# A change to a kernel

A Trainium2 kernel in raw Bass. Each change is traced through the code before it is run; then its result is given, and at the end why.

## The inputs

From the reference program:

~~~python
kernel_name = 'mk_xattn_ffn_d2_seqx_r8_4cc5ed'
~~~

The reference program's inputs, by name, type and shape:

~~~text
x: float32 [32, 128, 128]
ctx_1024: float32 [32, 128, 128]
mask_BxSxS2_ik1: int32 [32, 128, 128]
L0_xattn_Wq: float32 [128, 128]
L0_xattn_Wk: float32 [128, 128]
L0_xattn_Wv: float32 [128, 128]
L0_xattn_Wo: float32 [128, 128]
L0_ffn_W1: float32 [512, 128]
L0_ffn_b1: float32 [512]
L0_ffn_W2: float32 [128, 512]
L0_ffn_b2: float32 [128]
L1_xattn_Wq: float32 [128, 128]
L1_xattn_bq: float32 [128]
L1_xattn_Wk: float32 [32, 128]
L1_xattn_bk: float32 [32]
L1_xattn_Wv: float32 [32, 128]
L1_xattn_bv: float32 [32]
L1_xattn_Wo: float32 [128, 128]
L1_xattn_bo: float32 [128]
L1_xattn_ln_g: float32 [128]
L1_xattn_ln_b: float32 [128]
L1_ffn_wg_red: float32 [16, 128]
L1_ffn_wg: float32 [8, 16]
L1_ffn_w1: float32 [8, 128, 512]
L1_ffn_b1: float32 [8, 512]
L1_ffn_w2: float32 [8, 512, 128]
L1_ffn_b2: float32 [8, 128]
~~~

## The kernel

This version passes the check below. Parts that the changes do not touch are left out, as marked.

~~~python
from contextlib import ExitStack
import numpy as np
import concourse.bass as bass
from concourse import mybir
ALU = mybir.AluOpType
ACT = mybir.ActivationFunctionType
AX = mybir.AxisListType
F32 = mybir.dt.float32
BF16 = mybir.dt.bfloat16
F16 = mybir.dt.float16
I32 = mybir.dt.int32
B, S, D = 32, 128, 128
HEADS, DK = 16, 8
KV1 = 4
FF = 512
FC = FF // 128
EXPERTS, GATE = 8, 16
QUARTERS = 4
HQ = HEADS // QUARTERS
PAIR = 2 * S
PAIRS = B // 2
BODY = 6
AHEAD = 8
START = -4
EARLY = 6
NB = (B - AHEAD) // BODY
# ... lines 27 to 34 stand in the diff
SCALE = float(1.0 / np.sqrt(np.float32(DK)))
MASKED = -float(2.0 ** 100)
LN_EPS = 1e-5
RW = 2 * D + 4
SCORE_AT, TOKEN_AT = 2 * D, 2 * D + 1
TOKENS = B * S
# ... lines 41 to 43 left out
TURNS = 3
BIG_ROUND = 12582912.0
def build(nc, a, out):
    ctx = ExitStack()
    with ctx:
        def sb(name, shape, dt=F32):
            return ctx.enter_context(nc.sbuf_tensor(name, shape, dt))
        sems = {}
        def sem(name):
            if name not in sems:
                sems[name] = ctx.enter_context(nc.semaphore(name))
# ... lines 55 to 63 stand in the diff
        HEADED = bank[5][:, 0:HEADS * HALF]
        QK = bank[6]
        OUTT, OUTP = bank[7][:, 0:128], bank[7][:, 128:256]
        XR = sb("XR", [128, B, RW])
        X = XR[:, :, D:2 * D]
        eye = sb("eye", [128, 128])
        eyeb = sb("eyeb", [128, 128], BF16)
        ones = sb("ones", [128, 128])
        warm = sb("warm", [128, 1])
        negI = sb("negI", [128, 128], BF16)
        upper = sb("upper", [128, 128], BF16)
        cosT = sb("cosT", [128, 128])
        sinT = sb("sinT", [128, 128])
# ... lines 77 to 95 left out
        mask = sb("mask", [128, BODY, 128], BF16)
# ... lines 97 to 101 left out
        xnT = sb("xnT", [128, PAIR])
        shift = sb("shift", [128, 2])
        rotA = [sb(f"rotA{i}", [128, PAIR]) for i in range(2)]
        rotB = [sb(f"rotB{i}", [128, PAIR]) for i in range(2)]
# ... lines 106 to 118 stand in the diff
        onorm = sb("onorm", [128, 128])
        ostat = sb("ostat", [128, 6])
# ... lines 121 to 128 left out
        fxnT = sb("fxnT", [128, 2, PAIR])
        hT = sb("hT", [128, 2, FC, PAIR])
        qred = sb("qred", [128, 2])
        qgam = sb("qgam", [128, 2])
        def carve(tile, *widths):
            flat = tile[:].rearrange("p h s -> p (h s)").bitcast(F32)
# ... lines 135 to 149 stand in the diff
        wgn = sb("wgn", [EXPERTS, 3])
        wgs = sb("wgs", [EXPERTS, 2, GATE])
# ... lines 152 to 155 left out
        spent = P32[:].rearrange("p c n -> p (c n)")
# ... lines 157 to 161 left out
        sums = sb("sums", [128, B // 4, EXPERTS], BF16)
        order = sb("order", [128, B])
        sloti = sb("sloti", [128, B], I32)
# ... lines 165 to 170 stand in the diff
        base = sb("base", [1, BLOCKS], I32)
        ends = sb("ends", [1, EXPERTS], I32)
        expert = sb("expert", [1, BLOCKS], I32)
        before = sb("before", [128, 128], BF16)
        onesb = sb("onesb", [128, 128], BF16)
        rows_d = nc.dram_tensor("expert_rows", [(EXPERTS + 1) * REGION, RW], F32, kind="Internal").ap()
        xd = a["x"].rearrange("b s d -> s b d")
        maskd = a["mask"].rearrange("b q k -> q b k")
        ctxd = a["ctxT"]
# ... lines 180 to 186 stand in the diff
            (W1Q[:], a["W1Q"]), (W1K[:], a["W1K"]), (W1V[:], a["W1V"]), (W1O[:], a["W1O"]),
            (cols[:, 0:4], a["cols"]),
# ... lines 189 to 197 left out
            (M1[:], a["M1"].rearrange("e p n -> p e n")),
            (M2[:], a["M2"].rearrange("e (c p) n -> p e c n", p=128)),
# ... lines 200 to 205 stand in the diff
            step(t, t % BODY)
        def run_early(step, p):
            if isinstance(p, int) and p >= PAIRS - EARLY:
                run(step, p - (PAIRS - EARLY) - AHEAD)
        def body_loop(eng, step, first=-AHEAD):
            for t in range(first, BODY):
# ... lines 212 to 226 left out
        def is_batch(t):
            return not isinstance(t, int) or 0 <= t < B
# ... lines 229 to 232 left out
        def turn(k):
            return k // 2 % 3
        def turns(k):
            return body["i"] + k // BODY + 1
# ... lines 237 to 249 left out
        def _(sp):
# ... lines 251 to 256 left out
            def attention(L):
                T0, P0 = L * B, L * PAIRS
                n_kv = (HEADS, KV1)[L]
                def known(value):
                    return value if isinstance(value, int) else sp.snap(value)
                def load_ctx(k):
                    p, b = pair(k), turn(k)
                    if is_pair(p):
                        read, column = known(p + P0 - 2), known(p * PAIR)
                        sp.wait_ge(sem("v_projected"), count(read))
                        sp.dma_start(ctxT[b][:], ctxd[:, bass.ds(column, PAIR)]).then_inc(sem(f"ctx_loaded{L}{b}"), 16)
                def load_adj(k):
                    p, b = pair(k), turn(k)
                    if is_pair(p):
                        made, row = known(p - 2), known(p * 2)
                        sp.wait_ge(sem("mask_made"), count(made))
                        sp.dma_start(adj[b][:], maskd[:, bass.ds(row, 2), :]).then_inc(sem(f"adj_loaded{b}"), 16)
# ... lines 274 to 297 stand in the diff
                        stack_q(j + 4)
                    else:
# ... lines 300 to 306 left out
            for t in range(-AHEAD, START):
                run(step, t)
                if t == -AHEAD + 1:
                    for dst, src in other_loads:
                        sp.dma_start(dst, src).then_inc(sem("weights_loaded"), 16)
# ... lines 312 to 317 stand in the diff
            sp.wait_ge(sem("zeros_set"), 1)
            sp.dma_start(rows_d[0:DUMMIES * 128, 0:2 * D].rearrange("(n p) w -> p n w", p=128),
                         zero.unsqueeze(1).broadcast_to([128, DUMMIES, 2 * D])).then_inc(sem("rows_blank"), 16)
            sp.dma_start(rows_d[0:DUMMIES * 128, 2 * D:RW], a["tails"][0:DUMMIES * 128]).then_inc(sem("rows_blank"), 16)
            sp.dma_start(blank[:, :, 2 * D:RW], a["tails"][DUMMIES * 128:].rearrange("(e p) w -> p e w", p=128)
                         ).then_inc(sem("tails_loaded"), 16)
            body_loop(sp, attention(1))
            sp.wait_ge(sem("tails_loaded"), 16)
            sp.wait_ge(sem("ends_ready"), 1)
            for e in range(EXPERTS):
                row = sp.value_load(ends[0:1, e:e + 1], min_val=0, max_val=(EXPERTS + 1) * REGION - 128)
                sp.dma_start(rows_d[bass.ds(row, 128), :], blank[:, e, :]).then_inc(sem("rows_blank"), 16)
# ... lines 330 to 342 left out
            rows = {}
# ... lines 344 to 354 left out
        def _(pe):
# ... lines 356 to 364 left out
            def attention(L):
                T0, P0 = L * B, L * PAIRS
                n_kv = (HEADS, KV1)[L]
                m = n_kv * DK
                NORM = (2, 4)[L]
                WQ, WK, WV, WO = ((W0[:, 0, :], W0[:, 2, :], W0[:, 4, :], W0[:, 5, :]) if L == 0 else
                                  (W1Q[:], W1K[:], W1V[:], W1O[:]))
                def xn_transposes(k, t):
                    p = pair(k)
                    if is_pair(p):
# ... lines 375 to 377 left out
                        for b in range(2):
                            mm = nc.tensor.transpose(XNT[:, b * S:(b + 1) * S], xn[:, b, :], eye[:])
                        mm.then_inc(sem("xn_transposed"), 1)
                def project_q(k, half):
                    p = pair(k)
                    if is_pair(p) and half <= 1 - L:
# ... lines 384 to 389 left out
                        mm = nc.tensor.matmul(QK[:, half * PAIR:(half + 1) * PAIR], W0[:, 1, :] if half else WQ, xnT[:],
# ... lines 391 to 393 left out
                def project_k(k, half):
                    p, b = pair(k), turn(k)
                    if is_pair(p) and half <= 1 - L:
# ... lines 397 to 402 left out
                        mm = nc.tensor.matmul(QK[0:m, half * PAIR:(half + 1) * PAIR], W0[:, 3, :] if half else WK, ctxT[b][:],
                                              start=True, stop=True)
                        if half == 1 - L:
                            mm.then_inc(sem("k_projected"), 1)
                def project_v(k, t):
                    p, b = pair(k), turn(k)
                    if is_pair(p):
# ... lines 410 to 412 left out
                        headed_seen(t - 1)
                        for h in range(2):
# ... lines 415 to 480 stand in the diff
                        pe.wait_ge(sem("outs_ready"), t + T0 + 1)
                        headed_seen(t - 1)
                        if k % 2 == 0:
                            pe.wait_ge(sem("v_ready"), pairs_before(pair(k + 4)) + P0 + 1)
                        else:
                            pe.wait_ge(sem("xnT_ready"), pairs_before(pair(k + 7)) + P0 + 1)
                        for n in range(2):
                            mm = nc.tensor.transpose(HEADED[:, n * 128:(n + 1) * 128], outs[:, n, :], eye[:])
                        mm.then_inc(sem("headed"), 1)
                def max_transpose(t):
                    pe.wait_ge(sem("attn_added"), count((t + T0) - 3))
# ... lines 492 to 498 stand in the diff
                        if L == 0:
                            pe.wait_ge(sem("out_norm0"), 2 * t + 2)
                        else:
                            pe.wait_ge(sem("out_centred"), t + 1)
                        pe.wait_ge(sem("outT_ready"), count(t + T0))
                        nc.tensor.transpose(OUTT, (onorm if L == 0 else oln)[:], eye[:]).then_inc(sem("out_transposed"), 1)
                def out_project(t):
                    if is_batch(t):
                        if is_batch(t + 3):
                            pe.wait_ge(sem("negmaxT_ready"), t + T0 + 4)
                        pe.wait_ge(sem("outT_ready"), t + T0 + 1)
                        mm = nc.tensor.matmul(OUTP, oT[:], WO, start=True, stop=True)
                        mm.then_inc(sem("out_projected"), 1)
                def project(j, half):
                    if j % 2 == 0:
                        project_q(j + 6, half)
                    else:
# ... lines 516 to 535 stand in the diff
                        xn_transposes(j + 7, t)
                    out_project(t - 2)
                return step
            def ffn(early):
                def transposes(p, b):
                    if is_pair(p):
                        pe.wait_ge(sem("f_xn_ready"), 2 * p + 2)
                        pe.wait_ge(sem("f_xnT_ready"), count(p - 1))
                        for h in range(2):
                            mm = nc.tensor.transpose(bank[b][:, h * S:(h + 1) * S], fxn[:, b, h, :], eye[:])
                        mm.then_inc(sem("f_transposed"), 1)
                def up(p, b):
                    if is_pair(p):
                        pe.wait_ge(sem("f_xnT_ready"), p + 1)
                        for c in range(FC):
                            if c % 2 == 0:
                                pe.wait_ge(sem("f_relu"), count(FC * (p - 1) + c + 2))
                            mm = nc.tensor.matmul(bank[2 + c // 2][:, c % 2 * PAIR:(c % 2 + 1) * PAIR], F1[:, c * 128:(c + 1) * 128],
# ... lines 554 to 556 left out
                def down(p, b):
                    pe.wait_ge(sem("f_relu"), FC * (p + 1))
                    for h in range(2):
                        pe.wait_ge(sem("f_added"), count(2 * p + h - 1))
                        for c in range(FC):
                            mm = nc.tensor.matmul(bank[(4, 7)[h]][:, 0:128], hT[:, b, c, h * S:(h + 1) * S], F2[:, c, :],
# ... lines 563 to 575 left out
            def gate():
                G = B // 4
                def transposes(g):
# ... lines 579 to 581 left out
                    for h in range(4):
                        mm = nc.tensor.transpose(bank[g % 2][:, h * S:(h + 1) * S], XR[:, 4 * g + h, 0:D], eye[:])
# ... lines 584 to 624 left out
            def experts():
                def step(j, r, turn):
# ... lines 627 to 639 left out
                    if not isinstance(j, int) or 0 <= j < BLOCKS:
# ... lines 641 to 645 left out
                        for c in range(FC):
                            mm = nc.tensor.matmul(bank[4 + r][:, 0:D], bhT[r][:, c * 128:(c + 1) * 128],
# ... lines 648 to 664 left out
        def _(act):
            act.wait_ge(sem("ones_set"), 1)
            nc.scalar.activation(warm[:], ones[:, 0:1], ACT.Exp).then_inc(sem("warm"), 1)
            def attention(L):
                T0, P0 = L * B, L * PAIRS
                def evac_xnT(k):
                    p = pair(k)
                    if is_pair(p):
                        act.wait_ge(sem("xn_transposed"), p + P0 + 1)
                        act.wait_ge(sem("q_projected"), count(p + P0))
                        nc.scalar.copy(xnT[:], XNT).then_inc(sem("xnT_ready"), 1)
                def whole(k, which):
                    p = pair(k)
                    if is_pair(p):
                        m = (128, KV1 * DK)[which]
                        nm = "qk"[which]
                        act.wait_ge(sem(f"{nm}_projected"), p + P0 + 1)
                        act.wait_ge(sem(f"{nm}_pieces"), count(3 * (p + P0)))
                        nc.scalar.activation(full[which][0:m, :], QK[0:m, 0:PAIR], ACT.Identity, bias=cols[0:m, which:which + 1]
                                             ).then_inc(sem(f"{nm}_full"), 1)
                def high(k, which):
                    p = pair(k)
                    if is_pair(p):
# ... lines 688 to 694 stand in the diff
                    if is_pair(p):
                        n_kv = (HEADS, KV1)[L]
# ... lines 697 to 713 stand in the diff
                    if is_batch(t):
                        act.wait_ge(sem("negmax_transposed"), t + T0 + 1)
# ... lines 716 to 722 stand in the diff
                        act.wait_ge(sem("out_projected"), count(t + T0))
                        if L == 0:
                            nc.scalar.copy(oT[:], OUTT).then_inc(sem("outT_ready"), 1)
                        else:
                            nc.scalar.activation(oT[:], OUTT, ACT.Identity, bias=cols[:, 3:4], scale=cols[:, 2:3]
                                                 ).then_inc(sem("outT_ready"), 1)
                def normalise(k):
                    p = pair(k)
                    if is_pair(p):
                        act.wait_ge(sem("shifted"), 2 * (p + P0) + 2)
                        act.wait_ge(sem("xn_transposed"), count(p + P0))
                        for i in range(2):
                            x = X[:, 2 * p + i, :] if isinstance(p, int) else X[:, bass.ds(p * 2 + i, 1), :].rearrange("p o d -> p (o d)")
# ... lines 736 to 749 stand in the diff
                        if j % 2 == 0:
# ... lines 751 to 760 stand in the diff
            def ffn(early):
                def evac_xnT(p, b):
                    if is_pair(p):
                        act.wait_ge(sem("f_transposed"), p + 1)
                        act.wait_ge(sem("f_up"), count(2 * (p - 1)))
                        nc.scalar.copy(fxnT[:, b, :], bank[b][:, 0:PAIR]).then_inc(sem("f_xnT_ready"), 1)
                def relus(p, b):
                    if is_pair(p):
                        for c in range(FC):
# ... lines 770 to 781 left out
            def gate():
                G = B // 4
                def normalise(g):
                    t = 4 * g + 3
                    nc.scalar.activation(XR[:, t, 0:D], X[:, t, :], ACT.Identity, bias=mshift[:, t:t + 1], scale=mrstd[:, t:t + 1]
                                         ).then_inc(sem("m_xn_act"), 1)
# ... lines 788 to 829 left out
        def _(pool):
# ... lines 831 to 833 left out
            nc.gpsimd.memset(blank[:], 0.0).then_inc(sem("zeros_set"), 1)
            pool.wait_ge(sem("powers_set"), 3)
            pool.wait_ge(sem("zeros_set"), 1)
# ... lines 837 to 845 left out
            def attention(L):
                T0, P0 = L * B, L * PAIRS
                def whole(k, which):
                    p = pair(k)
                    if is_pair(p):
                        nm = "qk"[which]
# ... lines 852 to 854 left out
                def cut(k, which):
                    p = pair(k)
                    if is_pair(p):
                        nm = "qk"[which]
# ... lines 859 to 883 left out
                def step(t, j):
                    k, which = (j + 4, 1) if j % 2 == 0 else (j + 5, 0)
# ... lines 886 to 889 left out
                    cut(k, which)
# ... lines 891 to 895 left out
                return step
# ... lines 897 to 903 stand in the diff
            nc.gpsimd.tensor_tensor(wgn[:, 1:2], wgn[:, 0:1], powers[0:EXPERTS, 4:5], ALU.pow).then_inc(sem("gate_norm"), 1)
# ... lines 905 to 909 left out
            def ffn_bias(p):
                if is_pair(p):
                    pool.wait_ge(sem("f_xn_ready"), 2 * p + 2)
                    x = X[:, 2 * p:2 * p + 2, :] if isinstance(p, int) else X[:, bass.ds(p * 2, 2), :]
                    nc.gpsimd.tensor_tensor(x, x, rowsb[:, 2:3, :].broadcast_to([128, 2, 128]), ALU.add).then_inc(sem("f_biased"), 1)
# ... lines 915 to 952 left out
        def _(dve):
# ... lines 954 to 958 left out
            heads = Vc[:].rearrange("p b (h e) -> p (b h) e", e=VCOL)
# ... lines 960 to 976 left out
            def attention(L):
                T0, P0 = L * B, L * PAIRS
                n_kv = (HEADS, KV1)[L]
# ... lines 980 to 989 left out
                def rotate(k, which):
# ... lines 991 to 993 left out
                    nm = "qk"[which]
                    dve.wait_ge(sem(f"{nm}_projected"), p + P0 + 1)
                    dve.wait_ge(sem(f"{nm}_full"), count(p + P0))
                    for tab, dst, off in ((cosT, rotA, 0), (sinT, rotB, PAIR)):
                        ins = nc.vector.tensor_tensor(
                            dst[which][:].rearrange("p (b s) -> p b s", b=2),
                            QK[:, off:off + PAIR].rearrange("p (b s) -> p b s", b=2),
                            tab[:].unsqueeze(1).broadcast_to([128, 2, 128]), ALU.mult)
                        ins.then_inc(sem(f"{nm}_rotated"), 1)
                def values(k):
                    p, j = pair(k), k % BODY
# ... lines 1005 to 1011 stand in the diff
                        nc.vector.tensor_tensor(v, src, bias, ALU.add).then_inc(sem("v_ready"), 1)
                def make_mask(k):
                    p = pair(k)
# ... lines 1015 to 1043 stand in the diff
                        dve.wait_ge(sem("headed"), t + T0 + 1)
                        nc.vector.reciprocal(rden[:], headed[:, :, DK:VW].rearrange("p h o -> p (h o)")).then_inc(sem(f"out_norm{L}"), 1)
                def norm_out(t):
                    if is_batch(t):
                        if L == 0:
                            dve.wait_ge(sem("out_transposed"), count(t + T0))
                        dve.wait_ge(sem(f"out_norm{L}"), NORM * t + 1)
                        nc.vector.tensor_tensor(onorm[:].rearrange("p (h d) -> p h d", d=DK), headed[:, :, 0:DK],
                                                rden[:].unsqueeze(2).broadcast_to([128, HEADS, DK]), ALU.mult).then_inc(sem(f"out_norm{L}"), 1)
# ... lines 1053 to 1080 left out
                def step(t, j):
# ... lines 1082 to 1084 left out
                    maxima(t + 2, 0, j + 2)
                    if L:
                        centre_out(t - 2)
                    if j % 2 == 0:
                        x_stats(j + 8)
# ... lines 1090 to 1105 stand in the diff
                        out_stats(t - 1)
                return step
            def ffn(early):
# ... lines 1109 to 1115 left out
                def normalise(p, b):
                    if is_pair(p):
                        dve.wait_ge(sem("f_transposed"), count(p - 1))
                        norm_apply("f_xn_ready", p, 2, x_of(p), fmv[:, b], frstd[:, b], lambda i: fxn[:, b, i, :])
# ... lines 1120 to 1223 left out
            def experts():
# ... lines 1225 to 1243 left out
                nc.vector.tensor_tensor(brest[:], M2b[:], bpieces[:], ALU.subtract).then_inc(sem("bias_cut"), 1)
                dve.wait_ge(sem("bias_cut"), 6)
                nc.vector.tensor_copy(bpieces[32:64], brest[32:64]).then_inc(sem("bias_cut"), 1)
                nc.vector.tensor_copy(bpieces[64:96], brest[64:96]).then_inc(sem("bias_cut"), 1)
                dve.wait_ge(sem("bias_cut"), 8)
                nc.vector.tensor_tensor(brest[64:96], brest[64:96], bpieces[64:96], ALU.subtract).then_inc(sem("bias_cut"), 1)
                dve.wait_ge(sem("bias_cut"), 9)
                nc.vector.tensor_copy(bpieces[64:96], brest[64:96]).then_inc(sem("biases_cut"), 1)
                block_loop(dve, step, -2, BLOCKS)
            step = attention(0)
# ... lines 1254 to 1260 stand in the diff
            dve.wait_ge(sem("weights_loaded"), LOADED)
            dve.wait_ge(sem("zeros_set"), 1)
# ... lines 1263 to 1267 left out
            for i, w in enumerate(FW):
                dve.wait_ge(sem("abs_total"), i + 1)
                nc.vector.tensor_scalar(qgam[:, i:i + 1], bank[i][:, 0:1], 1.0 / (FF * D), 1e-5, ALU.mult, ALU.add).then_inc(sem(f"quant{i}"), 1)
# ... lines 1271 to 1289 left out
            nc.vector.tensor_copy(wgT[:], bank[2][0:GATE, 0:EXPERTS]).then_inc(sem("gate_unitT"), 1)
# ... lines 1291 to 1295 left out
            experts()
def rope_tables():
# ... lines 1298 to 1309 stand in the diff
def by_packed_head():
    order = np.empty(HEADS, np.int64)
# ... lines 1312 to 1326 stand in the diff
    cosT, sinT = rope_tables()
    cols = np.zeros((128, 4), np.float32)
    cols[:, 0] = g["L1_xattn_bq"][order]
    cols[0:32, 1] = g["L1_xattn_bk"][order1]
    cols[:, 2] = g["L1_xattn_ln_g"][packed]
    cols[:, 3] = g["L1_xattn_ln_b"][packed]
    arrays = {
        "x": g["x"], "ctxT": g["ctx_1024"].reshape(B * S, D).T, "mask": g["mask_BxSxS2_ik1"],
# ... lines 1335 to 1341 left out
        "F1": g["L0_ffn_W1"].T, "F1b": g["L0_ffn_b1"].reshape(FC, 128).T, "F2": g["L0_ffn_W2"].T,
        "WG": g["L1_ffn_wg_red"].T, "wg": g["L1_ffn_wg"],
        "rank": (EXPERTS - np.arange(EXPERTS)).astype(np.float32),
        "M1": g["L1_ffn_w1"], "M1b": g["L1_ffn_b1"].reshape(EXPERTS, FC, 128).transpose(2, 0, 1), "M2": g["L1_ffn_w2"], "M2b": g["L1_ffn_b2"],
    }
    blanks = (DUMMIES + EXPERTS) * 128
    tails = np.zeros((blanks, RW - 2 * D), np.float32)
# ... lines 1349 to 1355 stand in the diff
    for name, v in arrays.items():
        v = np.ascontiguousarray(v)
        feeds[f"in_{name}"] = v
        aps[name] = nc.dram_tensor(f"in_{name}", v.shape, mybir.dt.from_np(v.dtype), kind="ExternalInput").ap()
    out = nc.dram_tensor("out_0", (TOKENS + (DUMMIES + EXPERTS) * 128, D), F32, kind="ExternalOutput").ap()
    build(nc, aps, out)
    r = run_bass_kernel_spmd(nc, [feeds], core_ids=[0])
    return r.results[0]["out_0"][0:TOKENS].reshape(B, S, D)
~~~

## The check

Each version is built for the chip and then run in the instruction-level simulator with its race detector on. The run must end, and the outputs must be finite and agree with the reference within bounds. A version can fail by a data race, a semaphore race, a deadlock, NaN or inf, wrong values, a read of memory that it has not written, or a refusal by the build. The simulator fills memory that was never written with NaN and refuses most reads of bytes that still belong to an earlier tile.

## Change 1, to the kernel above

~~~diff
--- before.py
+++ after.py
@@ -27,8 +27,9 @@
 QSLOT = (0, 0, 1, 0, 1, 2)
 KSLOT = (0, 1, 0, 2, 1, 0)
 SLOTS = len(QSLOT)
-TERMS = 96
-ROWS = TERMS + 3
+STRIDE = 8
+MAXROW = SLOTS
+TILE = 64
 VW = DK + 1
 VCOL = 32
 HALF = VCOL // 2
@@ -55,9 +56,10 @@
             return sems[name]
         def count(value):
             return max(value, 0) if isinstance(value, int) else value
-        bank = [ctx.enter_context(nc.psum_tensor(f"bank{i}", [128, 512], F32)) for i in range(8)]
-        SCORE = bank[0:2]
-        SCORET = bank[2:4]
+        SCORE = ctx.enter_context(nc.psum_tensor("score", [128, 2, 512], F32))
+        SCORET = ctx.enter_context(nc.psum_tensor("scoreT", [128, 2, 512], F32))
+        bank = [SCORE[:, 0, :], SCORE[:, 1, :], SCORET[:, 0, :], SCORET[:, 1, :]]
+        bank += [ctx.enter_context(nc.psum_tensor(f"bank{i}", [128, 512], F32)) for i in range(4, 8)]
         PVOUT = bank[4]
         MAXT = bank[7][:, 256:320].bitcast(BF16)
         XNT, VAL = bank[5][:, 0:PAIR], bank[5][:, PAIR:2 * PAIR]
@@ -106,13 +108,13 @@
         full = [sb(f"full{i}", [128, PAIR]) for i in range(2)]
         rest = [sb(f"rest{i}", [128, PAIR]) for i in range(2)]
         piece = [sb(f"piece{i}", [128, 3, PAIR], BF16) for i in range(2)]
-        Qs = [sb(f"Qs{i}", [128, HEADS, PAIR], BF16) for i in range(3)]
-        Ks = [sb(f"Ks{i}", [128, HEADS, PAIR], BF16) for i in range(3)]
+        Qs = [sb(f"Qs{i}", [128, HEADS // 2, PAIR], BF16) for i in range(3)]
+        Ks = [sb(f"Ks{i}", [128, HEADS // 2, PAIR], BF16) for i in range(3)]
         Vc = sb("Vc", [128, BODY, HEADS * VCOL])
-        negmax = sb("negmax", [128, 2, HEADS])
-        negrest = sb("negrest", [128, HEADS])
-        negp = sb("negp", [128, 8, HEADS], BF16)
-        negpT = [sb(f"negpT{i}", [3 * HEADS, 128], BF16) for i in range(2)]
+        negmax = sb("negmax", [128, 2, 2, HEADS // 2])
+        negrest = sb("negrest", [128, 2, HEADS // 2])
+        negp = sb("negp", [128, 2, DK, HEADS // 2], BF16)
+        negpT = [sb(f"negpT{i}", [128, 128], BF16) for i in range(2)]
         P32 = sb("P32", [128, QUARTERS, 512])
         outs = sb("outs", [128, 2, 128])
         rden = sb("rden", [128, HEADS])
@@ -135,15 +137,18 @@
             ends_ = np.cumsum(widths)
             assert ends_[-1] <= flat.shape[1]
             return [flat[:, int(e - w):int(e)] for e, w in zip(ends_, widths)]
-        *W1e, mxT0 = carve(Qs[0], FF, FF, FF, 512)
-        mxT1, brest, bpieces = carve(Qs[1], 512, EXPERTS * 128, EXPERTS * 64)
+        W1e = [sb(f"W1e{i}", [128, FF])[:] for i in range(TURNS)]
+        bhT = [sb(f"bhT{i}", [128, FF])[:] for i in range(TURNS)]
+        XA = [sb(f"XA{i}", [128, D])[:] for i in range(TURNS)]
+        XB = [sb(f"XB{i}", [128, RW - D])[:] for i in range(TURNS)]
+        bxT = [sb(f"bxT{i}", [128, 128])[:] for i in range(TURNS)]
+        by = [sb(f"by{i}", [128, D + 1])[:] for i in range(TURNS)]
+        mxT0, mxT1 = carve(Qs[0], 512, 512)
+        brest, = carve(Qs[1], EXPERTS * 128)
+        bpieces, *b1e = carve(Qs[2], EXPERTS * 64, *[FC] * TURNS)
         brest = brest[0:96, :].rearrange("p (e n) -> p e n", e=EXPERTS)
         bpieces = bpieces[0:96, :].bitcast(BF16).rearrange("p (e n) -> p e n", e=EXPERTS)
         thrice = sb("thrice", [96, 128], BF16)
-        bhT = carve(Ks[0], FF, FF, FF)
-        views = carve(Ks[1], *[D] * TURNS, *[RW - D] * TURNS, *[128] * TURNS, *[D + 1] * TURNS)
-        XA, XB, bxT, by = (views[i * TURNS:(i + 1) * TURNS] for i in range(4))
-        b1e = carve(Ks[2], *[FC] * TURNS)
         mxT = [mxT0, mxT1]
         xrT = [sb(f"xrT{i}", [GATE, 512]) for i in range(2)]
         wgT = sb("wgT", [GATE, EXPERTS])
@@ -165,6 +170,7 @@
         first = sb("first", [128, 3, EXPERTS + 1])
         blank = sb("blank", [128, EXPERTS, RW])
         zero = blank[:, 0, 0:2 * D]
+        nothing = blank[:, 0, 0:PAIR // 2].bitcast(BF16)
         blk = sb("blk", [1, BLOCKS])
         steps = sb("steps", [1, EXPERTS])
         place = sb("place", [1, 3, BLOCKS])
@@ -180,7 +186,6 @@
         first_loads = [
             (eye[:], a["eye"]), (W0[:], a["W0"].rearrange("n e m -> e n m")), (cosT[:], a["cosT"]), (sinT[:], a["sinT"]),
         ]
-        first_loads += [(Ks[i][TERMS:ROWS], a["ones"]) for i in range(3)]
         other_loads = [
             (F1[:], a["F1"]), (F2[:], a["F2"].rearrange("(c p) n -> p c n", p=128)), (wgr[:], a["wg"]),
             (eyeb[:], a["eyeb"]), (negI[:], a["negI"]), (upper[:], a["upper"]),
@@ -200,6 +205,8 @@
         ]
         X_CHUNKS = 4
         FIRST_LOADED, LOADED, EXPERTS_LOADED = 16 * len(first_loads), 16 * len(other_loads), 16 * len(expert_loads)
+        def rows_of(stack, s):
+            return stack[s:s + 15 * STRIDE + 1:STRIDE]
         body = {}
         def run(step, t):
             body["i"] = t // BODY
@@ -274,24 +281,25 @@
                 def stack_q(k):
                     p, b = pair(k), turn(k)
                     if is_pair(p):
-                        read, cut = known(8 * (p + P0 - 2)), known(3 * (p + P0) + 3)
+                        read, cut = known(4 * (p + P0 - 2)), known(3 * (p + P0) + 3)
                         sp.wait_ge(sem("scoresT_ready"), count(read))
                         sp.wait_ge(sem("q_pieces"), cut)
                         for s in range(SLOTS):
-                            sp.dma_start(Qs[b][s * DK:(s + 1) * DK, :, :],
+                            sp.dma_start(rows_of(Qs[b], s),
                                          piece[0][:, QSLOT[s], :]).then_inc(sem(f"q_stacked{L}{b}"), 16)
+                        sp.dma_start(rows_of(Qs[b], MAXROW), nothing).then_inc(sem(f"q_stacked{L}{b}"), 16)
                 def stack_k(k):
                     p, b = pair(k), turn(k)
                     if is_pair(p):
                         cut = known(3 * (p + P0) + 3)
                         sp.wait_ge(sem("k_pieces"), cut)
                         for s in range(SLOTS):
-                            sp.dma_start(Ks[b][s * DK:(s + 1) * DK, 0:n_kv, :],
+                            sp.dma_start(rows_of(Ks[b], s)[:, 0:n_kv // 2, :],
                                          piece[1][0:n_kv * DK, KSLOT[s], :]).then_inc(sem(f"k_stacked{L}{b}"), 16)
                 def max_rows(t, k):
                     if is_batch(t):
                         sp.wait_ge(sem("negmaxT_ready"), t + T0 + 1)
-                        sp.dma_start(Qs[turn(k)][TERMS:ROWS, :, k % 2 * S:(k % 2 + 1) * S],
+                        sp.dma_start(rows_of(Qs[turn(k)], MAXROW)[:, :, k % 2 * S:(k % 2 + 1) * S],
                                      negpT[k % 2][:]).then_inc(sem(f"max_rows{L}{k % 2}"), 16)
                 def step(t, j):
                     if j % 2 == 0:
@@ -312,6 +320,7 @@
                     for c in range(1, X_CHUNKS):
                         load_x_chunk(c)
             sp.wait_ge(sem("stacks_cleared"), 6)
+            sp.wait_ge(sem("zeros_set"), 1)
             body_loop(sp, step, START)
             for dst, src in expert_loads:
                 sp.dma_start(dst, src).then_inc(sem("experts_loaded"), 16)
@@ -415,66 +424,75 @@
                             o = VAL[:, h * 128:h * 128 + m]
                             mm = nc.tensor.matmul(o, ctxT[b][:, h * S:(h + 1) * S], WV, start=True, stop=True)
                         mm.then_inc(sem("v_projected"), 1)
-                def scores(t, c, k):
+                def masks(out, of_stationary, of_moving):
+                    for r, c in ((1, 0), (0, 1), (0, 0), (1, 1)):
+                        rows = slice(r * TILE, (r + 1) * TILE)
+                        nc.tensor.matmul(out[:, c, :].rearrange("p (h n) -> p h n", h=HQ), of_stationary[rows, :],
+                                         of_moving[rows, :].unsqueeze(1).broadcast_to([TILE, HQ, 128]),
+                                         start=(r != c), stop=False, skip_group_check=True)
+                def scores(t, half, k):
                     if not is_batch(t):
                         return
                     pb, tb = turn(k), k % 2
-                    if c == 0:
-                        pe.wait_ge(sem(f"q_stacked{L}{pb}"), 16 * SLOTS * turns(k))
+                    if half == 0:
+                        pe.wait_ge(sem(f"q_stacked{L}{pb}"), 16 * (SLOTS + 1) * turns(k))
                         pe.wait_ge(sem(f"k_stacked{L}{pb}"), 16 * SLOTS * turns(k))
                         if L:
                             pe.wait_ge(sem("mask_made"), pair(k) + 1)
-                    pe.wait_ge(sem("maxima"), count(4 * (t + T0) + c - 1))
-                    o = SCORE[c % 2]
+                    pe.wait_ge(sem("maxima"), count(2 * (t + T0) + half))
                     if L:
-                        nc.tensor.matmul(o[:].rearrange("p (h k) -> p h k", h=HQ), negI[:],
-                                         mask[:, k % BODY, :].unsqueeze(1).broadcast_to([128, HQ, 128]),
-                                         start=True, stop=False, skip_group_check=True)
+                        masks(SCORE, negI, mask[:, k % BODY, :])
                     for i in range(HQ):
-                        h = c * HQ + i
-                        kv = h if L == 0 else c
-                        mm = nc.tensor.matmul(o[:, i * 128:(i + 1) * 128], Qs[pb][0:TERMS, h, tb * S:(tb + 1) * S],
-                                              Ks[pb][0:TERMS, kv, tb * S:(tb + 1) * S],
-                                              start=(L == 0), stop=True, skip_group_check=bool(L))
+                        h = half * HQ + i
+                        kv = h if L == 0 else half
+                        for r in range(2):
+                            rows = slice(r * TILE, (r + 1) * TILE)
+                            mm = nc.tensor.matmul(SCORE[:, r, i * 128:(i + 1) * 128], Qs[pb][rows, h, tb * S:(tb + 1) * S],
+                                                  Ks[pb][rows, kv, tb * S:(tb + 1) * S],
+                                                  start=(L == 0), stop=True, skip_group_check=bool(L))
                     mm.then_inc(sem("scores_ready"), 1)
-                def scoresT(t, c, k):
+                def scoresT(t, half, k):
                     if not is_batch(t):
                         return
                     pb, tb = turn(k), k % 2
-                    if c == 0:
+                    if half == 0:
                         pe.wait_ge(sem(f"max_rows{L}{tb}"), 16 * (pair(k) + 1))
-                    pe.wait_ge(sem("exp_done"), count(4 * (t + T0) + c - 1))
-                    o = SCORET[c % 2]
+                    pe.wait_ge(sem("exp_done"), count(2 * (t + T0) + half))
                     if L:
-                        nc.tensor.matmul(o[:].rearrange("p (h q) -> p h q", h=HQ), mask[:, k % BODY, :],
-                                         negI[:].unsqueeze(1).broadcast_to([128, HQ, 128]),
-                                         start=True, stop=False, skip_group_check=True)
-                        mm = nc.tensor.matmul(o[:].rearrange("p (h q) -> p h q", h=HQ), Ks[pb][0:ROWS, c, tb * S:(tb + 1) * S],
-                                              Qs[pb][0:ROWS, c * HQ:(c + 1) * HQ, tb * S:(tb + 1) * S],
-                                              start=False, stop=True, skip_group_check=True)
+                        masks(SCORET, mask[:, k % BODY, :], negI)
+                        for r in range(2):
+                            rows = slice(r * TILE, (r + 1) * TILE)
+                            mm = nc.tensor.matmul(SCORET[:, r, :].rearrange("p (h q) -> p h q", h=HQ),
+                                                  Ks[pb][rows, half, tb * S:(tb + 1) * S],
+                                                  Qs[pb][rows, half * HQ:(half + 1) * HQ, tb * S:(tb + 1) * S],
+                                                  start=False, stop=True, skip_group_check=True)
                     else:
                         for i in range(HQ):
-                            h = c * HQ + i
-                            mm = nc.tensor.matmul(o[:, i * 128:(i + 1) * 128], Ks[pb][0:ROWS, h, tb * S:(tb + 1) * S],
-                                                  Qs[pb][0:ROWS, h, tb * S:(tb + 1) * S], start=True, stop=True)
+                            h = half * HQ + i
+                            for r in range(2):
+                                rows = slice(r * TILE, (r + 1) * TILE)
+                                mm = nc.tensor.matmul(SCORET[:, r, i * 128:(i + 1) * 128], Ks[pb][rows, h, tb * S:(tb + 1) * S],
+                                                      Qs[pb][rows, h, tb * S:(tb + 1) * S], start=True, stop=True)
                     mm.then_inc(sem("scoresT_ready"), 1)
                 def pairs_before(p):
                     return min(p, PAIRS - 1) if isinstance(p, int) else p
                 def headed_seen(t):
                     if not isinstance(t, int) or t >= 0:
                         pe.wait_ge(sem(f"out_norm{L}"), NORM * t + 2)
-                def pv(t, c, k):
+                def pv(t, half, k):
                     if not is_batch(t):
                         return
-                    if c == 0:
+                    if half == 0:
                         pe.wait_ge(sem("outs_ready"), count(t + T0))
                         pe.wait_ge(sem("v_ready"), (pair(k) + P0) + 1)
-                    pe.wait_ge(sem("exp_done"), 4 * (t + T0) + c + 1)
-                    for i in range(HQ):
-                        at = (packed_head(c, i) if L == 0 else c) * VCOL - c % 2 * HALF
-                        mm = nc.tensor.matmul(PVOUT[VCOL * i:VCOL * (i + 1), c // 2 * 128:(c // 2 + 1) * 128],
-                                              Vc[:, k % BODY, at:at + VCOL], P32[:, c, i * 128:(i + 1) * 128],
-                                              start=(c % 2 == 0), stop=(c % 2 == 1))
+                    pe.wait_ge(sem("exp_done"), 2 * (t + T0) + half + 1)
+                    for r in range(2):
+                        c = half * 2 + r
+                        for i in range(HQ):
+                            at = (packed_head(c, i) if L == 0 else c) * VCOL - r * HALF
+                            mm = nc.tensor.matmul(PVOUT[VCOL * i:VCOL * (i + 1), half * 128:(half + 1) * 128],
+                                                  Vc[:, k % BODY, at:at + VCOL], P32[:, c, i * 128:(i + 1) * 128],
+                                                  start=(r == 0), stop=(r == 1))
                     mm.then_inc(sem("pv_done"), 1)
                 def regroup(t, k):
                     if is_batch(t):
@@ -492,7 +510,7 @@
                     if is_batch(t):
                         pe.wait_ge(sem("negmax_split"), 4 * (t + T0) + 4)
                         pe.wait_ge(sem("negmaxT_ready"), count(t + T0))
-                        nc.tensor.transpose(MAXT, negp[:].rearrange("p c h -> p (c h)"),
+                        nc.tensor.transpose(MAXT, negp[:].rearrange("p r d h -> p (r d h)"),
                                             eyeb[:]).then_inc(sem("negmax_transposed"), 1)
                 def out_transpose(t):
                     if is_batch(t):
@@ -516,20 +534,16 @@
                         project_k(j + 5, half)
                 def step(t, j):
                     scores(t + 2, 0, j + 2)
+                    pv(t - 1, 1, j - 1)
                     scoresT(t, 0, j)
-                    for c in range(QUARTERS):
-                        pv(t - 1, c, j - 1)
                     project(j, 0)
+                    regroup(t - 1, j - 1)
+                    project(j, 1)
+                    max_transpose(t + 1)
+                    scores(t + 2, 1, j + 2)
+                    pv(t, 0, j)
+                    out_transpose(t - 2)
                     scoresT(t, 1, j)
-                    scores(t + 2, 1, j + 2)
-                    project(j, 1)
-                    scoresT(t, 2, j)
-                    max_transpose(t + 1)
-                    regroup(t - 1, j - 1)
-                    scores(t + 2, 2, j + 2)
-                    scoresT(t, 3, j)
-                    out_transpose(t - 2)
-                    scores(t + 2, 3, j + 2)
                     if j % 2 == 0:
                         project_v(j + 4, t)
                     else:
@@ -688,7 +702,7 @@
                         m = 128 if L == 0 or which == 0 else KV1 * DK
                         nm = "qk"[which]
                         act.wait_ge(sem(f"{nm}_full"), p + P0 + 1)
-                        act.wait_ge(sem(f"{nm}_stacked{L}{turn(k - 2)}"), count(16 * SLOTS * turns(k - 2)))
+                        act.wait_ge(sem(f"{nm}_stacked{L}{turn(k - 2)}"), count(16 * (SLOTS + 1 - which) * turns(k - 2)))
                         nc.scalar.copy(piece[which][0:m, 0, :], full[which][0:m, :]).then_inc(sem(f"{nm}_high"), 1)
                 def values(k):
                     p = pair(k)
@@ -697,17 +711,17 @@
                         src = VAL.rearrange("p (b n) -> p b n", b=2)[:, :, 0:n_kv * DK]
                         j = k % BODY
                         act.wait_ge(sem("v_projected"), p + P0 + 1)
-                        act.wait_ge(sem("pv_done"), count(8 * (p + P0) - 16))
+                        act.wait_ge(sem("pv_done"), count(4 * (p + P0) - 8))
                         nc.scalar.copy(Vc[:, j:j + 2, 0:n_kv * VCOL].rearrange("p b (h e) -> p b h e", e=VCOL)[:, :, :, 0:DK],
                                        src.rearrange("p b (h d) -> p b h d", d=DK)).then_inc(sem("v_ready"), 1)
-                def exps(t, c):
-                    if is_batch(t):
-                        act.wait_ge(sem("scoresT_ready"), 4 * (t + T0) + c + 1)
-                        act.wait_ge(sem("pv_done"), count(4 * (t + T0) + c - 3))
-                        nc.scalar.activation(P32[:, c, :], SCORET[c % 2][:], ACT.Exp, scale=SCALE).then_inc(sem("exp_done"), 1)
+                def exps(t, half):
+                    if is_batch(t):
+                        act.wait_ge(sem("scoresT_ready"), 2 * (t + T0) + half + 1)
+                        act.wait_ge(sem("pv_done"), count(2 * (t + T0) + half - 1))
+                        nc.scalar.activation(P32[:, half * 2:half * 2 + 2, :], SCORET[:], ACT.Exp, scale=SCALE).then_inc(sem("exp_done"), 1)
                 def evac_outs(t):
                     if is_batch(t):
-                        act.wait_ge(sem("pv_done"), 4 * (t + T0) + 4)
+                        act.wait_ge(sem("pv_done"), 2 * (t + T0) + 2)
                         act.wait_ge(sem("headed"), count(t + T0))
                         nc.scalar.copy(outs[:].rearrange("p c q -> p (c q)"), PVOUT[:, 0:256]).then_inc(sem("outs_ready"), 1)
                 def evac_max(t, k):
@@ -716,7 +730,7 @@
                         if is_batch(t - 3):
                             act.wait_ge(sem("out_transposed"), (t + T0) - 2)
                         act.wait_ge(sem(f"max_rows{L}{k % 2}"), count(16 * pair(k)))
-                        nc.scalar.copy(negpT[k % 2][:], MAXT[0:3 * HEADS, :]).then_inc(sem("negmaxT_ready"), 1)
+                        nc.scalar.copy(negpT[k % 2][:], MAXT).then_inc(sem("negmaxT_ready"), 1)
                 def evac_out(t):
                     if is_batch(t):
                         act.wait_ge(sem("out_transposed"), t + T0 + 1)
@@ -736,14 +750,12 @@
                             nc.scalar.activation(xn[:, i, :], x, ACT.Identity, bias=shift[:, i:i + 1], scale=rstd[:, i:i + 1]
                                                  ).then_inc(sem("xn_ready"), 1)
                 def step(t, j):
+                    evac_outs(t - 1)
                     exps(t, 0)
-                    evac_outs(t - 1)
                     if j % 2 == 0:
                         high(j + 4, 1)
                     else:
                         high(j + 5, 0)
-                        normalise(j + 7)
-                    exps(t, 1)
                     evac_max(t + 1, j + 1)
                     evac_out(t - 2)
                     if L:
@@ -751,10 +763,11 @@
                             whole(j + 6, 0)
                         else:
                             whole(j + 5, 1)
-                    exps(t, 2)
+                    exps(t, 1)
+                    if j % 2 == 1:
+                        normalise(j + 7)
                     if L == 0 and j % 2 == 0:
                         values(j + 4)
-                    exps(t, 3)
                     if j % 2 == 1:
                         evac_xnT(j + 7)
                 return step
@@ -897,7 +910,7 @@
             step = attention(0)
             run(step, -AHEAD)
             for i in range(3):
-                nc.gpsimd.memset(Qs[i][0:TERMS], 0.0).then_inc(sem("stacks_cleared"), 1)
+                nc.gpsimd.memset(Qs[i][:], 0.0).then_inc(sem("stacks_cleared"), 1)
             for t in range(-AHEAD + 1, START):
                 run(step, t)
             pool.wait_ge(sem("gate_unit"), 2)
@@ -1005,7 +1018,7 @@
                     if is_pair(p):
                         m = n_kv * DK
                         dve.wait_ge(sem("v_projected"), p + P0 + 1)
-                        dve.wait_ge(sem("pv_done"), count(8 * (p + P0) - 16))
+                        dve.wait_ge(sem("pv_done"), count(4 * (p + P0) - 8))
                         v = Vc[:, j:j + 2, 0:n_kv * VCOL].rearrange("p b (h e) -> p b h e", e=VCOL)[:, :, :, 0:DK]
                         bias = rowsb[:, 0, 0:m].rearrange("p (h d) -> p h d", d=DK).unsqueeze(1).broadcast_to([128, 2, n_kv, DK])
                         src = VAL.rearrange("p (b n) -> p b n", b=2)[:, :, 0:m].rearrange("p b (h d) -> p b h d", d=DK)
@@ -1015,29 +1028,30 @@
                     if not is_pair(p):
                         return
                     dve.wait_ge(sem(f"adj_loaded{turn(k)}"), 16 * turns(k))
-                    dve.wait_ge(sem("scoresT_ready"), count(8 * (p + P0) - 16))
+                    dve.wait_ge(sem("scoresT_ready"), count(4 * (p + P0) - 8))
                     for i in range(2):
                         ins = nc.vector.scalar_tensor_tensor(mask[:, (k + i) % BODY, :], adj[turn(k)][:, i, :], 0.0, upper[:],
                                                              ALU.is_equal, ALU.max)
                     ins.then_inc(sem("mask_made"), 1)
-                def maxima(t, c, k):
-                    if is_batch(t):
-                        dve.wait_ge(sem("scores_ready"), 4 * (t + T0) + c + 1)
-                        nc.vector.tensor_reduce(negmax[:, k % 2, c * HQ:(c + 1) * HQ], SCORE[c % 2][:].rearrange("p (h k) -> p h k", h=HQ),
+                def maxima(t, half, k):
+                    if is_batch(t):
+                        dve.wait_ge(sem("scores_ready"), 2 * (t + T0) + half + 1)
+                        nc.vector.tensor_reduce(negmax[:, k % 2, :, half * HQ:(half + 1) * HQ],
+                                                SCORE[:].rearrange("p r (h k) -> p r h k", h=HQ),
                                                 AX.X, ALU.max, negate=True).then_inc(sem("maxima"), 1)
                 def split_max_high(t, k):
                     if is_batch(t):
-                        dve.wait_ge(sem("maxima"), 4 * (t + T0) + 4)
+                        dve.wait_ge(sem("maxima"), 2 * (t + T0) + 2)
                         dve.wait_ge(sem("negmax_transposed"), count(t + T0))
-                        nc.vector.tensor_copy(negp[:, 0, :], negmax[:, k % 2, :]).then_inc(sem("negmax_split"), 1)
+                        nc.vector.tensor_copy(negp[:, :, 0, :], negmax[:, k % 2]).then_inc(sem("negmax_split"), 1)
                 def split_max_rest(t, k):
                     if is_batch(t):
                         dve.wait_ge(sem("negmax_split"), 4 * (t + T0) + 1)
-                        nm = negmax[:, k % 2, :]
-                        nc.vector.tensor_tensor(negrest[:], nm, negp[:, 0, :], ALU.subtract).then_inc(sem("negmax_split"), 1)
-                        nc.vector.tensor_tensor(negp[:, 1, :], nm, negp[:, 0, :], ALU.subtract).then_inc(sem("negmax_split"), 1)
+                        nm = negmax[:, k % 2]
+                        nc.vector.tensor_tensor(negrest[:], nm, negp[:, :, 0, :], ALU.subtract).then_inc(sem("negmax_split"), 1)
+                        nc.vector.tensor_tensor(negp[:, :, 1, :], nm, negp[:, :, 0, :], ALU.subtract).then_inc(sem("negmax_split"), 1)
                         dve.wait_ge(sem("negmax_split"), 4 * (t + T0) + 3)
-                        nc.vector.tensor_tensor(negp[:, 2, :], negrest[:], negp[:, 1, :], ALU.subtract).then_inc(sem("negmax_split"), 1)
+                        nc.vector.tensor_tensor(negp[:, :, 2, :], negrest[:], negp[:, :, 1, :], ALU.subtract).then_inc(sem("negmax_split"), 1)
                 headed = HEADED.rearrange("p (h e) -> p h e", e=HALF)
                 def denominators(t):
                     if is_batch(t):
@@ -1090,16 +1104,14 @@
                     elif L:
                         values(j + 3)
                         make_mask(j + 3)
-                    maxima(t + 2, 1, j + 2)
+                    denominators(t - 1)
+                    norm_out(t - 1)
                     if L == 0:
                         if j % 2 == 0:
                             rotate(j + 6, 0)
                         else:
                             rotate(j + 5, 1)
-                    denominators(t - 1)
-                    norm_out(t - 1)
-                    maxima(t + 2, 2, j + 2)
-                    maxima(t + 2, 3, j + 2)
+                    maxima(t + 2, 1, j + 2)
                     if L:
                         tile_stats(t - 3)
                     if L:
@@ -1254,7 +1266,7 @@
             dve.wait_ge(sem("x_loaded0"), 16)
             run(step, -AHEAD)
             for i in range(3):
-                nc.vector.memset(Ks[i][0:TERMS], 0.0).then_inc(sem("stacks_cleared"), 1)
+                nc.vector.memset(Ks[i][:], 1.0).then_inc(sem("stacks_cleared"), 1)
             dve.wait_ge(sem("first_loaded"), FIRST_LOADED)
             for t in range(-AHEAD + 1, START):
                 run(step, t)
@@ -1298,12 +1310,12 @@
     inv = (1.0 / np.power(np.float32(10000.0), np.arange(0, DK, 2, dtype=np.float32) / np.float32(DK))).astype(np.float32)
     f = np.outer(np.arange(S, dtype=np.float32), inv).astype(np.float32)
     c, s = np.cos(f).astype(np.float32), np.sin(f).astype(np.float32)
-    cosT = np.zeros((DK, HEADS, S), np.float32)
-    sinT = np.zeros((DK, HEADS, S), np.float32)
+    cosT = np.zeros((2, DK, HEADS // 2, S), np.float32)
+    sinT = np.zeros((2, DK, HEADS // 2, S), np.float32)
     for i in range(DK // 2):
-        cosT[2 * i] = cosT[2 * i + 1] = c[:, i]
-        sinT[2 * i] = -s[:, i]
-        sinT[2 * i + 1] = s[:, i]
+        cosT[:, 2 * i] = cosT[:, 2 * i + 1] = c[:, i]
+        sinT[:, 2 * i] = -s[:, i]
+        sinT[:, 2 * i + 1] = s[:, i]
     return cosT.reshape(128, S), sinT.reshape(128, S)
 def packed_head(c, i):
     return c // 2 * 2 * HQ + i * 2 + c % 2
@@ -1312,15 +1324,15 @@
     for h in range(HEADS):
         order[packed_head(h // HQ, h % HQ)] = h
     return (order[:, None] * DK + np.arange(DK)).reshape(-1)
-def by_component(heads):
-    return np.arange(heads * DK).reshape(heads, DK).T.reshape(-1)
+def by_tile(heads):
+    return np.arange(heads * DK).reshape(2, 2, heads // QUARTERS, DK).transpose(1, 3, 0, 2).reshape(-1)
 def kernel(**inputs):
     import ml_dtypes
     import concourse.bacc as bacc
     from concourse.bass_utils import run_bass_kernel_spmd
     g = {k: np.asarray(v) for k, v in inputs.items()}
-    order = by_component(HEADS)
-    order1 = by_component(KV1)
+    order = by_tile(HEADS)
+    order1 = by_tile(KV1)
     swap = order ^ 1
     packed = by_packed_head()
     wq, wk = g["L0_xattn_Wq"], g["L0_xattn_Wk"]
@@ -1349,7 +1361,6 @@
     tails[:, TOKEN_AT - 2 * D] = (TOKENS + np.arange(blanks, dtype=np.int32)).view(np.float32)
     arrays["tails"] = tails
     arrays["before"] = np.triu(np.ones((128, 128)), 1).astype(ml_dtypes.bfloat16)
-    arrays["ones"] = np.ones((ROWS - TERMS, HEADS, PAIR), ml_dtypes.bfloat16)
     arrays["blk"] = np.arange(BLOCKS, dtype=np.float32)
     nc = bacc.Bacc("TRN2", target_bir_lowering=False, num_devices=1)
     feeds, aps = {}, {}
~~~

### Trace

1. Inventory, in diff order.
   - Constants: `TERMS`/`ROWS` give way to `STRIDE=8`, `MAXROW=6`, `TILE=64`.
   - PSUM: `SCORE` is banks 0-1 and `SCORET` banks 2-3, each one tensor.
   - SBUF: `Qs`/`Ks` halve to 8 head columns; `negmax`, `negp`, `negpT` are reshaped; most of the expert buffers move out of the carves.
   - `nothing` is a zero view of `blank`; the `ones` load goes.
   - SP: rows are strided by 8, a seventh `q_stacked` DMA is added, `max_rows` targets row 6, and a `zeros_set` wait is added.
   - PE: 64-row tiles, `masks`, halves instead of quarters, a new step order.
   - ACT, DVE: counts by halves, steps reordered.
   - Memsets: all of `Qs` to 0, all of `Ks` to 1.
   - Host: `cosT`/`sinT` and `by_tile`.

2. Layout. `by_tile(16)` orders components as (r, d, half, i). The DMA from `piece[0][:, slot, :]`, 128 rows, into `rows_of(Qs[b], s)`, 16x8 rows, sends source row 8m+h' to partition 8m+s, head column h', with m=8r+d and h'=4*half+i. The partition is 64r+8d+s, so tile r holds head 8*half+4r+i, which is c=2*half+r. The last partition for s=6 is 126. For `KV1=4`, source row 2m+half lands in column `half`, and `kv = half` with tile r gives head c. The tables have axes (r, d, h', s), matching. The partition step of 8 stands in dim 0 and only in DMAs.

3. Are rows 6 and 7 harmless in `scores`, which now reads all 64 rows of each tile? `Ks` rows 6 and 7 are 1.0; `Qs` row 7 stays 0 from `memset(Qs[i][:], 0.0)`. Row 6 holds old maxima after reuse, so each pair needs the `nothing` DMA. `nothing` is 128 fp32 = 256 bf16 columns of `blank[:, 0]`; the tails load touches only columns 256 up. SP waits `zeros_set` before the body loop, and before START `stack_q(j + 4)` sees p = -2 and -1, no pair. `scores` waits 16*7 per turn, so the zeros have landed.

4. Can row 6 be zeroed or filled too early? `stack_q` waits `scoresT_ready >= 4*(p-2)`. At p=3 that is 4, all of pair 0 (2 batches, 2 halves), the previous owner of slot 0. At p=15 it is 52, pairs 0 to 12. `max_rows(t)` waits `negmaxT_ready`, whose chain passes both `maxima` of t and so both `scores` of t. The other batch's columns are disjoint. `high` waits 7 DMAs for q and 6 for k via `SLOTS + 1 - which`.

5. Max rows. `negp` (r, d, h') transposes to partition 64r+8d+h'; the DMA to 16x8 rows gives partition 8(8r+d)+6, column h'. Planes d=0,1,2 are written by the splits. Planes 3-7 now enter `scoresT` against K=1, where formerly only rows 0:48 of `MAXT` were copied. Their initialisation is not printed; `MAXT` already took all 128 columns of `negp`, so nothing printed shows them unwritten or nonzero. This remains a risk, not a finding.

6. Banks and row tiles. The Trainium skill's PSUM page says different row tiles must not write one bank at once. `masks` issues (r1,b0), (r0,b1), (r0,b0), (r1,b1). Each second writer of a bank follows an equally long matmul on its own row tile, issued after the other tile's write of that bank; the TensorE page says matmuls start and complete in program order. Then r=0 uses bank 0 and r=1 bank 1. The first write per bank has `start=True` over 512 columns, the second adds the other 64 K-rows, and the score matmuls use `start=False`. In L0 every score matmul is a complete group.

7. Buffer counts. `scores(t, half)` waits `maxima >= 2t+half`, every earlier read of both banks. `scoresT` waits `exp_done >= 2t+half` likewise. `exps` waits `pv_done >= 2t+half-1`: for t=5, half=1 that is 10, batch 4 both halves, the last reader of that half of `P32`. Values wait `4p-8`: p=3 gives 4, pair 0. `make_mask` has the same arithmetic. `pv` starts at r=0 and stops at r=1 per quadrant; half 1 clears bits only after half 0 is complete.

8. PE/DVE cycle? At step t DVE runs `denominators(t-1)` and `norm_out(t-1)` before `maxima(t+2,1)`. `norm_out(t-1)` in L0 waits `out_transposed >= t-1`, that is `out_transpose(t-2)`, which PE issues after `scores(t+2,1)` and `pv(t,0)`. `scores(t+2,1)` needs `2(t+2)+1` maxima, so only `maxima(t+2,0)`, already past. `pv(t,0)` needs `exps(t,0)` and `evac_outs(t-1)`, both early on ACT. No cycle closes. `regroup(t-1)` needs `pv(t-1,1)`, issued earlier.
   The splits of t+1 must lie in the three omitted lines before `maxima(t+2,0)`, since the rest of the DVE step is printed; the old order also needed them before `maxima(t+2,2)`.

9. PE/ACT cycle and bank 7. `evac_max(t+1)` waits `out_transposed >= t-1`, so the ACT read of `MAXT` follows both PE transposes. ACT stands there while PE needs only `exps(t,0)` to reach `out_transpose(t-2)`. `scoresT(t,1)` needs `exp_done >= 2t+1`, again `exps(t,0)`. `out_project(t-2)` waits `negmaxT_ready >= t+2`, satisfied by `evac_max(t+1)`. At the end, t+1=32 is no batch and the guard drops that wait.
   `values(j+4)` after `exps(t,1)` reads what PE projected by the step's end; `regroup` asks only for pairs from earlier ACT steps.

10. Phase changes. L1 `scores(0,0)` writes bank 1 sooner than before, but PE has waited `f_xnT_ready` for p=15 in `up`, so both FFN transposes were read. Banks 2-3 are covered by `f_relu` in `down`. Pair 15 of L0 and pair 0 of L1 share slot 0 with the FFN between them.

11. Space and legality. The stacks shrink by 6x4096 = 24576 B; the new buffers take 6144+6144+1536+1584+1536+1548 = 18492 B. Carves: 512+512 = 1024 words exactly, 1024 exactly, 512+12. The two-bank reads by VectorE and ScalarE use one instruction each; the Trainium skill's advanced-details page says one instruction may read several banks. Each matmul output stays in one bank. Partition starts 0 and 64 suit 64-row tiles. `negmax[:, k%2, :, 4 columns]` matches the [2,4] reduce shape.
    `mxT1`, `bpieces` and `b1e` change slots, but the attention users of those slots precede the gate and expert phases; the exact waits are not printed.

12. Weighing. No printed line yields a certain failure. The riskiest new access is the full-row read in `scores`, closed by the seventh `q_stacked` DMA and `16 * (SLOTS + 1) * turns(k)`. Unprinted are the clearing of `negp` planes 3-7 and the waits before the moved expert buffers. The forecast is that the version should pass.

Verdict before the run: it passes the check (chance of passing: 80 in 100).

### Result

The version failed with a data race.

~~~text
PsumBankConflict: PSUM bank conflict (core 0): PE WRITE(score) and the earlier PE WRITE(score) both use PSUM bank 0, partitions 0-31, and nothing orders them: the earlier instruction is PE instruction #2064 and engine PE is only synchronized with PE instructions through #2061. PSUM collision: two Tensor Engine matmuls from different row tiles (stationary operands at SBUF partitions 64 and 0, tiling mode 64x128) write the same PSUM bank quadrant (partitions 0-127 and 0-127) without ordering. The PE array runs different row tiles of one tiling mode concurrently; on trn2 this is NRT error 1004 (PSUM_COLLISION) at 4 or more fp32 columns per matmul and silently wrong sums at 1-2 columns.
Prior Instruction I-3384 :  PE Matmult wait:S[maxima]>=64 out=[dt.float32@score_set:[[1024, 128], [1, 512]]] in=[dt.bfloat16@mask_set+49152:[[768, 64], [0, 4], [1, 128]], dt.bfloat16@negI_set+8192:[[128, 64], [1, 128]]] start_tensor_calc=True stop_tensor_calc=False tile_size=(64, 128) tile_position=(64, 0) 
Current Instruction I-3386 :  PE Matmult out=[dt.float32@score_set:[[1024, 128], [1, 512]]] in=[dt.bfloat16@mask_set:[[768, 64], [0, 4], [1, 128]], dt.bfloat16@negI_set:[[128, 64], [1, 128]]] start_tensor_calc=False stop_tensor_calc=False tile_size=(64, 128) tile_position=(0, 0) 
~~~

## Trying a fix

The message names two writes of bank 0 on PE: I-3384, tile_position (64, 0), and I-3386, (0, 0), both in 64x128 mode. The wait maxima >= 64 on I-3384 is `2 * (t + T0) + half` with T0 = 32, so this is `scores(0, 0)` of L = 1, inside `masks`. Its order puts (r1, c0) first and (r0, c0) third. PE instruction #2064 is the earlier write, and PE is synchronized only through #2061. Step 6 took program order as enough, but row tiles of one mode run concurrently. The line `for r, c in ((1, 0), (0, 1), (0, 0), (1, 1)):` set it off; bank 1 and both banks of `SCORET` have the same slip. Each bank needs its mask from one row tile, or a wait or an explicit drain between the two writes. One 128-row matmul per bank gives the same sum without a semaphore, and mends both callers at once.

~~~diff
--- before.py
+++ after.py
@@ -426,9 +426,8 @@
                         mm.then_inc(sem("v_projected"), 1)
                 def masks(out, of_stationary, of_moving):
-                    for r, c in ((1, 0), (0, 1), (0, 0), (1, 1)):
-                        rows = slice(r * TILE, (r + 1) * TILE)
-                        nc.tensor.matmul(out[:, c, :].rearrange("p (h n) -> p h n", h=HQ), of_stationary[rows, :],
-                                         of_moving[rows, :].unsqueeze(1).broadcast_to([TILE, HQ, 128]),
-                                         start=(r != c), stop=False, skip_group_check=True)
+                    for c in range(2):
+                        nc.tensor.matmul(out[:, c, :].rearrange("p (h n) -> p h n", h=HQ), of_stationary[:, :],
+                                         of_moving[:, :].unsqueeze(1).broadcast_to([128, HQ, 128]),
+                                         start=True, stop=False, skip_group_check=True)
                 def scores(t, half, k):
                     if not is_batch(t):
~~~

Each bank now gets one full-height mask matmul with `start=True`, then only the 64-row matmuls of its own r, so no two row tiles of the 64x128 mode share a bank. The full 128 rows give the sum of the two former halves. The new adjacency is a 128-row write followed by a 64-row write in one bank; the message limits the hazard to one tiling mode. No count or buffer moves. What remains is a fault later in L1 or in the experts that this one hid. Chance of passing: 84 in 100.

The patched version passed the check.

The run confirms that one full-height mask matmul per bank removes the conflict and that it hid no second fault in L1 or the experts that the check finds; the patched version was not run on a chip. The patch cures the fault at both callers. The mask matmuls are no longer split into row tiles, while the score matmuls keep theirs. The printed code shows no further place to mend.

## Why change 1 failed

The deciding rule comes from the message and the Trainium skill's PSUM page: different row tiles of one tiling mode may not write one bank quadrant at once, and software must order them. Queue order is not that order. Before the change the mask matmul took all 128 rows and the score matmuls 96 or 99, so these matmuls brought no bank two row tiles.

Chip harm is unclear. The PSUM page measured collisions between row tiles. The TensorE page has matmuls start and end in program order, and the intervening equally long matmul on row tile 0 likely delays the second write of bank 0 past the first. This exact sequence was not run on a chip, and that timing is no promised synchronisation.

The trace in hindsight. Step 6 went wrong. It cited the ban on different row tiles in one bank, then dismissed it: "the TensorE page says matmuls start and complete in program order". Completion order does not exclude overlap: the same page shows row tiles starting about 4 ns apart. The printed tuple with no wait inside the loop was enough to forecast the data race.

Step 6 also misdescribed bank 1. Its second writer, (1, 1), follows (1, 0) on its own row tile, but (1, 0) is issued before the other tile's write (0, 1), not after it. The delay argument therefore did not hold as stated for bank 1.

Step 12's "No printed line yields a certain failure" falls with step 6. The risk of step 5, planes 3-7 of `negp`, is also in the patched version, whose simulator run did not object. The space sums of step 11 recount correctly.

To carry over. When a full-height matmul is split into row tiles, list the row tile of every write to each PSUM bank quadrant. Two different row tiles of one tiling mode there need a real ordering; issue order, or a matmul of equal length between them, does not count as one.
